# A change to a kernel

A Trainium2 kernel in raw Bass. Each change is traced through the code before it is run; then its result is given, and at the end why.

## The inputs

The reference program's inputs, by name, type and shape:

~~~text
x: float32 [2, 256, 256]
ctx_1024: float32 [2, 4096, 256]
mask_1x1xSxS2_bk1: bool [1, 1, 256, 4096]
L0_xattn_w_q: float32 [256, 256]
L0_xattn_b_q: float32 [256]
L0_xattn_w_k: float32 [256, 256]
L0_xattn_b_k: float32 [256]
L0_xattn_w_v: float32 [256, 256]
L0_xattn_b_v: float32 [256]
L0_xattn_w_o: float32 [256, 256]
L0_xattn_b_o: float32 [256]
L0_attn_Wq: float32 [256, 256]
L0_attn_Wk: float32 [256, 256]
L0_attn_Wv: float32 [512, 256]
L0_attn_Wg: float32 [512, 256]
L0_attn_Wo: float32 [256, 512]
L0_attn_gnorm_w: float32 [128]
L0_ffn_gate_w: float32 [256, 8]
L0_ffn_gate_b: float32 [8]
L0_ffn_expert_w: float32 [8, 256, 256]
L0_ffn_expert_b: float32 [8, 256]
~~~

## The kernel

This version passes the check below. Parts that the changes do not touch are left out, as marked.

~~~python
from contextlib import ExitStack, contextmanager
import numpy as np
import concourse.bass as bass
from concourse import mybir
F32 = mybir.dt.float32
BF16 = mybir.dt.bfloat16
I32 = mybir.dt.int32
U8 = mybir.dt.uint8
U16 = mybir.dt.uint16
ALU = mybir.AluOpType
ACT = mybir.ActivationFunctionType
AXX = mybir.AxisListType.X
AXXY = mybir.AxisListType.XY
P = 128
NB = 2
NQ = 256
D = 256
NKEY = 4096
NBLK = NKEY // P
NH, DK = 16, 16
QT = NQ // P
TT = NB * QT
KIN = D // P
KB = 7
CH = KB * P
HC = CH // 2
G = 4
NG = NH // G
STAGES = NB * NG
E1 = DK + 1
PADV = 32
VROW = NH * E1 + PADV - E1
NCH = 5
W0_OWN = NBLK - KB * (NCH - 1)
K_PART = (0, 1, 2, 0, 1, 0)
Q_PART = (0, 0, 0, 1, 1, 2)
NPROD = len(K_PART)
MROW = NPROD * DK
KROWS = MROW + 3
HF = P // DK
# ... lines 41 to 45 left out
NE = 8
# ... lines 47 to 49 left out
TILES = QT * G
NT = STAGES * TILES
# ... lines 52 to 58 stand in the diff
    for m in range(NT):
        st, i = divmod(m, TILES)
# ... lines 61 to 63 left out
TILE_STEP = tile_steps()
TILES_AT = {n: [m for m in range(NT) if TILE_STEP[m] == n] for n in range(-1, NU)}
# ... lines 66 to 75 stand in the diff
    XB_USES += [("rows", ROWS_AT[n_])] if n_ in ROWS_AT and ROWS_AT[n_] > 1 else []
# ... lines 77 to 90 stand in the diff
         ("y", 2), ("y", 3), ("w", 1), ("n3", 2), ("n3", 3), ("w", 2), ("w", 3)]
SIDES = [("ro", 0), ("ro", 1), ("logit", 0), ("logit", 1), ("bias", 0), ("ro", 2), ("ro", 3), ("bias", 1),
         ("logit", 2), ("logit", 3), ("bias", 2), ("bias", 3)]
TURN_AT = {what: n for n, what in enumerate(TURNS)}
SIDE_AT = {what: n for n, what in enumerate(SIDES)}
TB, SIDE = 0, 2
AT_BANKS = (0, 1, 5, 6)
# ... lines 98 to 101 left out
PAIR_BANKS = (5, 6, 1, 7)
RET_BANKS = (1, 7, 3, 4)
class Chunk:
    def __init__(self, sems, it, loop):
        self.sems, self.it, self.loop = sems, it, loop
    def __getitem__(self, name):
        return self.sems[name]
    def at(self, name, n):
        return self.sems[name], (self.it * PER[name] + n if self.loop else n)
def build(nc, a):
    with ExitStack() as ctx:
# ... lines 113 to 116 left out
        ident = sb("ident", [P, P])
        identb = sb("identb", [P, P], BF16)
        ones = sb("ones", [P, P])
        onesb = sb("onesb", [3, 512], BF16)
        x_in = sb("x_in", [P, TT, D])
        xbo = sb("xbo", [P, TT, D])
        xn = sb("xn", [P, TT, D])
        xnT = sb("xnT", [P, KIN, TT * P])
        wq = sb("wq", [P, KIN, D])
        wk = sb("wk", [P, KIN, D])
        wv = sb("wv", [P, KIN, D])
        wo = sb("wo", [P, KIN, D])
        bq = sb("bq", [P, KIN])
        bq4 = sb("bq4", [P, KIN])
        bk = sb("bk", [P, KIN])
        bv = sb("bv", [P, KIN])
        bo_row = sb("bo_row", [P, D])
# ... lines 134 to 140 left out
        index = sb("index", [1, NCH])
        code = sb("code", [1, 2, NCH])
        blocks = sb("blocks", [P, NBLK])
        flags = sb("flags", [P, 2, NBLK])
        wnd = sb("wnd", [1, 12, NCH])
        first_of = sb("first_of", [1, NCH])
        chunk_list = sb("chunk_list", [1, NCH], I32)
        n_more = sb("n_more", [1, 1], I32)
        only_first = sb("only_first", [1, 1], I32)
        pad_row = sb("pad_row", [1, NCH])
# ... lines 151 to 157 left out
        ctxT = sb("ctxT", [P, NB, KIN, CH])
# ... lines 159 to 162 left out
        kpart = sb("kpart", [P, KIN, 3, CH], BF16)
        kstack = sb("kstack", [P, NB, NH, CH], BF16)
        qstack = sb("qstack", [P, NH, NB, NQ], BF16)
        vals = sb("vals", [P, NB, KB, VROW])
# ... lines 167 to 178 left out
        stats = sb("stats", [P, TT, 6])
# ... lines 180 to 195 left out
        qpart = prob_room[:, 0:KIN * 3 * TT * P // 2].bitcast(BF16).rearrange("p (f c t) -> p f c t", f=KIN, c=3)
        q_rest = prob_room[:, KIN * 3 * TT * P // 2:KIN * 3 * TT * P // 2 + KIN * TT * P].rearrange("p (f t) -> p f t", f=KIN)
        ctx_loop = w_late[:, 0:NB * KIN * CH].rearrange("p (b f k) -> p b f k", b=NB, f=KIN)
# ... lines 199 to 215 left out
        at_tok = late2[:, 0:TT * D].rearrange("p (t c) -> p t c", t=TT)
        y_tok = late2[:, 1024:1024 + TT * NV].rearrange("p (t c) -> p t c", t=TT)
# ... lines 218 to 224 stand in the diff
            dve_post out_written settled windows_added""".split()
        s = {n: sem(n) for n in names}
        mask_loaded = [sem(f"mask_loaded{t}") for t in range(QT)]
        last = Chunk({n: sem(n) for n in PER}, 0, False)
        loop_sems = {n: sem(f"loop_{n}") for n in PER}
        block = ctx.enter_context(nc.Block())
        def settle(eng):
# ... lines 232 to 242 stand in the diff
        def _(sp):
# ... lines 244 to 256 stand in the diff
                sp.dma_start(mask_k[:, :, :], a["maskT"][bass.ds(first * P, CH), :].rearrange("(t p) q -> p t q", p=P)
# ... lines 258 to 312 stand in the diff
            loops_done(sp, more)
            settle(sp)
            load_masks(last, first)
            window(last, True)
            for t in range(TT):
                sp.wait_ge(s["pair_read"], NE * (t + 1))
                sp.dma_start(a["out"][t * P:(t + 1) * P, :], x_in[:, t, :]).then_inc(s["out_written"], 16)
            sp.wait_ge(s["out_written"], 16 * TT)
        @block.gpsimd
        def _(pool):
            constants = ((onesb[:, :], 1.0), (ones[:, :], 1.0), (acc[:, :, :, :], 0.0), (mrun[:, :, :], FLOOR_NEG), (vals[:, :, :, :], 1.0))
# ... lines 324 to 330 stand in the diff
                pool.tensor_copy(pad[:, :], which).then_inc(c["pad_taken"], 1)
                pool.wait_ge(*c.at("pad_taken", 1))
# ... lines 333 to 335 left out
                pool.wait_ge(*c.at("k_cut", 2))
                settle(pool)
                for kt in range(1, KB):
                    keys = slice(kt * P, (kt + 1) * P)
# ... lines 340 to 346 left out
            def window(c, late):
                for st in range(STAGES):
                    pool.wait_ge(*c.at("alpha_ready", st + 1))
                    settle(pool)
                    pool.tensor_tensor(acc[:, st, :, :], acc[:, st, :, :],
                                       alpha[:, st % 4, :].unsqueeze(2).to_broadcast([P, TILES, E1]), ALU.mult).then_inc(c["scaled"], 1)
                    if late and st == 2:
                        pool.wait_ge(s["w_loaded"], 16)
                        pool.wait_ge(s["x_loaded"], 16 * TT)
                        for t in range(TT):
                            pool.tensor_tensor(xbo[:, t, :], x_in[:, t, :], bo_row[:, :], ALU.add).then_inc(s["xbo_ready"], 1)
            with each_window(pool, more) as c:
                hide_rest(c, pads[:, bass.ds(c.it + 1, 1)])
                window(c, False)
                settle(pool)
            hide_rest(last, pads[:, 0:1])
# ... lines 363 to 388 stand in the diff
                if n >= 2:
                    if c.loop:
                        settle(pe)
                    pe.wait_ge(*release(c, *PAIRS[n - 2]))
# ... lines 393 to 442 stand in the diff
                    pe.wait_ge(*c.at("hide_first", 2))
                    if masked:
                        pe.wait_ge(*c.at("hide_rest", 1))
                pair = take_pair(c, "m", m)
                h = G * g + j
                for half_ in range(2):
                    out = bank[:, pair + half_, 0:HC]
                    hides = masked or half_ == 0
                    mm = pe.matmul(out, qstack[0:MROW, h, b, qt * P:(qt + 1) * P], kstack[0:MROW, b, h, half_ * HC:(half_ + 1) * HC],
                                   start=True, stop=not hides, skip_group_check=True)
                    if masked:
                        mm = pe.matmul(out, identb[:, :], hide_q[:, qt, half_ * HC:(half_ + 1) * HC], start=False, stop=True, skip_group_check=True)
                    elif half_ == 0:
                        pe.matmul(out[:, 0:P], identb[:, :], hide_q[:, qt, 0:P], start=False, stop=True, skip_group_check=True)
                mm.then_inc(c["max_ready"], 1)
            def take_last_bank(c, kind, st):
                n = XB_AT[kind, st]
                if n:
                    if c.loop:
                        settle(pe)
                    kind, st = XB_USES[n - 1]
                    pe.wait_ge(*c.at("mrows_ready" if kind == "rows" else "combined", st + 1))
            def turn_rows(c, st):
                pe.wait_ge(*c.at("max_cut", st + 1))
                take_last_bank(c, "rows", st)
                for qt in range(QT):
                    mm = pe.transpose(xbank_b[0:3 * G, qt * P:(qt + 1) * P],
                                      mpart[:, st % 2, qt, :, :].rearrange("p c h -> p (c h)"), identb[:, :])
                mm.then_inc(c["rows_turned"], 1)
            def turn_outputs(c, st):
                pe.wait_ge(*c.at("outT_ready", st + 1))
                take_last_bank(c, "out", st)
                for qt in range(QT):
                    mm = pe.transpose(bank[:, XB, qt * P:(qt + 1) * P], outT[:, st % 2, qt * P:(qt + 1) * P], ident[:, :])
                mm.then_inc(c["out_turned"], 1)
            def scores(c, u, jj, masked):
                st, kt = divmod(u, KB)
                b, g = divmod(st, NG)
                n = 2 * u + jj
# ... lines 482 to 488 stand in the diff
                    h = G * g + 2 * jj + hh
                    mm = pe.matmul(out[:, hh * NQ:(hh + 1) * NQ], kstack[0:KROWS, b, h, kt * P:(kt + 1) * P], qstack[0:KROWS, h, b, :],
                                   start=(hh == 0 or not hides), stop=not hides, skip_group_check=True)
                if hides:
                    mm = pe.matmul(out, identb[:, :], hide_k[:, kt, :].unsqueeze(1).to_broadcast([P, 2, NQ]),
                                   start=False, stop=True, skip_group_check=True)
                mm.then_inc(c["score_ready"], 1)
            def weighted(c, u):
# ... lines 497 to 501 left out
                for j in range(G):
                    e = (G * g + j) * E1
                    mm = pe.matmul(bank[32 * j:32 * j + PADV, OB, 0:NQ], vals[:, b, kt, e:e + PADV],
                                   prob[:, (2 * u + j // 2) % PROBS, (j % 2) * NQ:(j % 2 + 1) * NQ], start=(kt == 0), stop=(kt == KB - 1),
# ... lines 506 to 529 stand in the diff
                    st, kt = divmod(n, KB)
# ... lines 531 to 536 left out
                    if tiles:
                        max_tile(c, tiles.pop(0), masked)
# ... lines 539 to 545 stand in the diff
                    if n in ROWS_AT:
                        turn_rows(c, ROWS_AT[n])
                    if tail and n == AT_TURNED:
                        pe.wait_ge(*c.at("max_read", NT))
# ... lines 550 to 736 left out
            for pr in range(1, 4):
# ... lines 738 to 765 stand in the diff
                act.wait_ge(*c.at("k_ready", n + 1))
                if n >= 2:
                    if c.loop:
                        settle(act)
                    act.wait_ge(*c.at(f"k_stacked{n - 2}", 96))
# ... lines 771 to 794 stand in the diff
                    if c.loop:
                        settle(act)
                    act.wait_ge(*c.at(f"mrows_loaded{st % 2}", 16 * (st // 2)))
                act.copy(mrows[:, st % 2, :], xbank_b[0:3 * G, 0:NQ]).then_inc(c["mrows_ready"], 1)
                act.wait_ge(*c.at("diff_ready", st + 1))
# ... lines 800 to 804 left out
            def outputs_out(c, st):
                act.wait_ge(*c.at("prob_used", KB * (st + 1)))
# ... lines 807 to 810 left out
                act.copy(outT[:, st % 2, :], bank[:, OB, 0:NQ]).then_inc(c["outT_ready"], 1)
            def exps(c, n):
                u, jj = divmod(n, 2)
                act.wait_ge(*c.at("score_ready", n + 1))
                if jj == 0 and u >= 3:
                    if c.loop:
# ... lines 817 to 823 stand in the diff
                assert TURNS[len(takes)] == (kind, t)
                act.wait_ge(s["turned"], len(takes) + 1)
                act.activation(out, src, ACT.Identity if "bias" in how else ACT.Copy, **how).then_inc(s["turn_taken"], 1)
# ... lines 827 to 829 left out
            def take_at(t):
                act.wait_ge(s["turned"], TURN_AT["at", t] + 1)
                act.activation(xnT[:, 0, t * P:(t + 1) * P], bank[:, turn_bank("at", t), 0:P], ACT.Identity, bias=bv[:, 0:1]).then_inc(s["at_half"], 1)
# ... lines 833 to 847 stand in the diff
                    if n and n % KB == 0:
# ... lines 849 to 854 stand in the diff
                        take_at(1)
# ... lines 856 to 860 left out
            def take_v(t):
                act.wait_ge(s["proj_ready"], 3 * t + 2)
                act.copy(v_tok[:, t, :], bank[:, 3, :]).then_inc(s["v_taken"], 1)
# ... lines 864 to 921 left out
        def _(dve):
# ... lines 923 to 928 left out
            def pre(ins, wait=True):
                then("dve_pre", ins, wait)
# ... lines 931 to 942 left out
            def normalize(which, src, tiles, done, between=()):
                t0, m = tiles[0], len(tiles)
                for t in tiles:
                    then(which, dve.bn_aggr(moments[:, t, :], stats[:, t, :]), t == tiles[-1])
                then(which, dve.tensor_scalar(nw[:, 0, 0:m], moments[:, t0:t0 + m, 1], EPS, None, ALU.add))
                rsqrt(which, nw[:, 0, 0:m], nw[:, 1, 0:m], nw[:, 2, 0:m], nw[:, 3, 0:m], between)
                for t in tiles:
                    dve.tensor_scalar(xn[:, t, :], src[:, t, :], moments[:, t, 0:1], nw[:, 3, t - t0:t - t0 + 1],
                                      ALU.subtract, ALU.mult).then_inc(s[done], 1)
            def layernorms(which, src, tiles, done, between=()):
                for t in tiles:
                    then(which, dve.bn_stats(stats[:, t, :], src[:, t, :]), t == tiles[-1])
                normalize(which, src, tiles, done, between)
# ... lines 956 to 961 stand in the diff
            starts = code[:, 1, :]
# ... lines 963 to 968 left out
            pre(dve.tensor_tensor(sums3.rearrange("p (c k) -> p c k", c=NBLK), quads[:, :, 0, :], quads[:, :, 1, :], ALU.add))
# ... lines 970 to 978 stand in the diff
                return row[:, 0:W0_OWN], row[:, W0_OWN:].rearrange("p (w k) -> p w k", k=KB)
            low, rest = windows_of(0)
            pre(dve.tensor_reduce(wnd[:, 0, 0:1], low, AXX, ALU.max), False)
            pre(dve.tensor_reduce(wnd[:, 0, 1:NCH], rest, AXX, ALU.max))
# ... lines 983 to 1006 stand in the diff
                def link(ins, wait=True):
                    done[0] += 1
                    ins.then_inc(c["dve_chain"], 1)
                    if wait:
                        dve.wait_ge(*c.at("dve_chain", done[0]))
                def keys_cut(n):
                    f = n % KIN
                    pair = A0 + 2 * (PAIR_AT["k", n] % 2)
                    rest = k_rest[:, n % 2, :]
                    dve.wait_ge(*c.at("k_hi", n + 1))
# ... lines 1017 to 1032 stand in the diff
                    dve.wait_ge(*c.at("max_ready", m + 1))
                    dve.tensor_reduce(cneg[:, st % 2, i:i + 1], bank[:, pair:pair + 2, 0:HC], AXXY, ALU.max, negate=True).then_inc(c["max_read"], 1)
                    if i == TILES - 1:
                        dve.wait_ge(*c.at("max_read", m + 1))
                        new_maximum(st)
                def new_maximum(st):
# ... lines 1039 to 1045 left out
                    dve.tensor_tensor(mdiff[:, st % 2, :], mnew[:, :], mrun[:, st, :], ALU.subtract).then_inc(c["diff_ready"], 1)
# ... lines 1047 to 1051 left out
                    link(dve.tensor_tensor(mrest[:, :, :], mv, mp[:, :, 0, :], ALU.subtract), wait=False)
                    link(dve.tensor_tensor(mp[:, :, 1, :], mv, mp[:, :, 0, :], ALU.subtract))
                    dve.tensor_tensor(mp[:, :, 2, :], mrest[:, :, :], mp[:, :, 1, :], ALU.subtract).then_inc(c["max_cut"], 1)
                    dve.wait_ge(*c.at("diff_ready", st + 1))
                    link(dve.tensor_copy(mrun[:, st, :], mnew[:, :]))
                def combine(st):
                    dve.wait_ge(*c.at("scaled", st + 1))
                    if c.loop:
                        settle(dve)
                    dve.wait_ge(*c.at("out_turned", st + 1))
# ... lines 1062 to 1081 stand in the diff
                    if n in OUT_AT:
                        combine(OUT_AT[n])
# ... lines 1084 to 1269 left out
~~~

## The check

Each version is built for the chip and then run in the instruction-level simulator with its race detector on. The run must end, and the outputs must be finite and agree with the reference within bounds. A version can fail by a data race, a semaphore race, a deadlock, NaN or inf, wrong values, a read of memory that it has not written, or a refusal by the build. The simulator fills memory that was never written with NaN and refuses most reads of bytes that still belong to an earlier tile.

## Change 1, to the kernel above

~~~diff
--- before.py
+++ after.py
@@ -52,7 +52,7 @@
 NU = STAGES * KB
 NVP = 4
 PROBS = 6
-WARM_UP = 24
+WARM_UP, WARM_AGAIN, WARM_LAST = 12, 6, 12
 FIRST_TILES = 12
 def tile_steps():
     out = []
@@ -66,10 +66,12 @@
 LAST_TILE = [TILE_STEP[st * TILES + TILES - 1] for st in range(STAGES)]
 ROWS_AT = {LAST_TILE[st] + 3: st for st in range(1, STAGES)}
 OUT_AT = {KB * (st + 1) + 1: st for st in range(STAGES - 1)}
-FIRST = [("k", 0), ("q", 0), ("k", 1)] + [("m", m) for m in range(8)] + [("k", 2), ("m", 8), ("m", 9), ("k", 3)]
-PAIRS = FIRST + [("m", m) for m in range(10, NT)]
+LATER = {4: ("k", 3), 14: ("v", 0), 18: ("v", 1)}
+PAIRS = [("k", 0), ("k", 1)] + [("m", m) for m in range(8)] + [("k", 2)] + [("m", m) for m in range(8, FIRST_TILES)]
+for n_ in range(NU):
+    PAIRS += [("m", m) for m in TILES_AT[n_]] + ([LATER[n_]] if n_ in LATER else [])
 PAIR_AT = {what: n for n, what in enumerate(PAIRS)}
-A0, S0, OB, XB = 0, 4, 6, 7
+A0, QB, S0, OB, XB = 0, 2, 4, 6, 7
 XB_USES = [("rows", 0), ("rows", 1)]
 for n_ in range(NU):
     XB_USES += [("out", OUT_AT[n_])] if n_ in OUT_AT else []
@@ -77,14 +79,14 @@
 XB_USES += [("out", STAGES - 1)]
 XB_AT = {what: n for n, what in enumerate(XB_USES)}
 AT_TURNED = 46
-DVE_CHAIN = 6 + 5 * STAGES
-PER = {"k_ready": 4, "k_hi": 4, "k_taken": 4, "k_cut": 4, "xnT_ready": 1, "xnT_evac": 2, "q_ready": KIN, "q_hi": KIN,
-       "q_taken": KIN, "q_cut": KIN, "v_ready": 8, "v_evac": 8, "max_ready": NT, "max_read": NT, "diff_ready": STAGES,
+DVE_CHAIN = 5 * STAGES
+PER = {"k_ready": 4, "k_hi": 4, "k_taken": 4, "k_mid": 4, "k_cut": 4, "v_ready": NVP + 2, "v_evac": NVP + 2,
+       "max_ready": NT, "max_read": NT, "diff_ready": STAGES,
        "max_cut": STAGES, "alpha_ready": STAGES, "rows_turned": STAGES, "mrows_ready": STAGES, "score_ready": 2 * NU,
        "prob_ready": 2 * NU, "prob_used": NU, "outT_ready": STAGES, "out_turned": STAGES, "scaled": STAGES,
        "combined": STAGES, "hide_first": 2, "hide_rest": 1, "pad_taken": 1, "masks_loaded": 32, "ctx_loaded0": 16, "ctx_loaded1": 16,
        "mrows_loaded0": 8 * STAGES, "mrows_loaded1": 8 * STAGES,
-       "k_stacked0": 96, "k_stacked1": 96, "k_stacked2": 96, "k_stacked3": 96, "q_stacked0": 96, "q_stacked1": 96,
+       "k_stacked0": 96, "k_stacked1": 96, "k_stacked2": 96, "k_stacked3": 96,
        "dve_chain": DVE_CHAIN}
 TURNS = [("at", 0), ("at", 1), ("n2", 0), ("n2", 1), ("at", 2), ("at", 3), ("qk", 0), ("n2", 2), ("qk", 1),
          ("n2", 3), ("qk", 2), ("qk", 3), ("y", 0), ("y", 1), ("n3", 0), ("n3", 1), ("w", 0),
@@ -218,7 +220,7 @@
         bank = ctx.enter_context(nc.psum_tensor("bank", [P, 8, 512], F32))
         xbank_b = bank[:, XB, :].bitcast(BF16)
         names = """x_loaded index_loaded wk_loaded wq_loaded wv_loaded w_loaded wo_loaded late_loaded const_ready ident_ready ones_loaded
-            wq_ready dve_pre xn_ready seen_ready seen_summed list_ready clear_ready pad_ready pad_spread pad_copied
+            bias_loaded wq_ready xnT_ready xnT_evac q_ready q_hi q_taken q_mid q_cut q_stacked0 q_stacked1 rest_ready dve_pre xn_ready seen_ready seen_summed list_ready clear_ready pad_ready pad_spread pad_copied
             xbo_ready at_ready at_half o_ready x1_taken n2_ready n3_ready turned turn_taken
             proj_ready v_taken tanh_ready rope_read rope_ready gated_ready att_ready att_done ret_ready
             sq_ready y_ready side_ready side_taken neg_max exp_ready w_ready pair_ready pair_read
@@ -232,11 +234,10 @@
             eng.sem_inc(s["settled"], 1)
         @contextmanager
         def each_window(eng, count):
-            with eng.Fori(0, 2) as twos:
-                with eng.If(twos * 2 < count):
-                    with eng.Fori(0, 2) as ones_:
-                        with eng.If(twos * 2 + ones_ < count):
-                            yield Chunk(loop_sems, twos * 2 + ones_, True)
+            with eng.If(count > 0):
+                with eng.Fori(0, NCH - 1) as it:
+                    with eng.If(it < count):
+                        yield Chunk(loop_sems, it, True)
         def loops_done(eng, count):
             eng.wait_ge(s["windows_added"], count + 1)
         @block.sync
@@ -244,13 +245,16 @@
             for t in range(QT):
                 sp.dma_start(mask_all[:, t, :], a["mask"][t * P:(t + 1) * P, :]).then_inc(mask_loaded[t], 16)
             sp.dma_start(index[:, :], a["index"]).then_inc(s["index_loaded"], 16)
+            sp.dma_start(bq[:, :], a["bq"]).then_inc(s["bias_loaded"], 16)
+            sp.dma_start(bk[:, :], a["bk"]).then_inc(s["bias_loaded"], 16)
+            sp.dma_start(wk[:, :, :], a["wk"].rearrange("(c p) n -> p c n", p=P)).then_inc(s["wk_loaded"], 16)
             sp.wait_ge(s["const_ready"], 1)
             sp.dma_start(kstack[MROW:KROWS, :, :, :].rearrange("r b h k -> r (b h k)").rearrange("r (n k) -> r n k", k=512),
                          onesb[:, :].unsqueeze(1).to_broadcast([3, NB * NH * CH // 512, 512])).then_inc(s["ones_loaded"], 16)
-            def load_ctx(c, first, tile):
-                for b in range(NB):
-                    sp.dma_start(tile[:, b, :, :], a["ctxT"][b, :, bass.ds(first * P, CH)].rearrange("(f p) k -> p f k", p=P)
-                                 ).then_inc(c[f"ctx_loaded{b}"], 16)
+            sp.dma_start(wv[:, :, :], a["wv"].rearrange("(c p) n -> p c n", p=P)).then_inc(s["wv_loaded"], 16)
+            def load_ctx(c, b, first, tile):
+                sp.dma_start(tile[:, b, :, :], a["ctxT"][b, :, bass.ds(first * P, CH)].rearrange("(f p) k -> p f k", p=P)
+                             ).then_inc(c[f"ctx_loaded{b}"], 16)
             def load_masks(c, first):
                 sp.dma_start(mask_q[:, :, :], a["mask"][:, bass.ds(first * P, CH)].rearrange("(t p) k -> p t k", p=P)
                              ).then_inc(c["masks_loaded"], 16)
@@ -258,55 +262,67 @@
                              ).then_inc(c["masks_loaded"], 16)
             def stack_keys(c, n):
                 b, f = divmod(n, KIN)
-                sp.wait_ge(*c.at("k_cut", n + 1))
-                for i, part in enumerate(K_PART):
-                    sp.dma_start(kstack[DK * i:DK * (i + 1), b, f * HF:(f + 1) * HF, :], kpart[:, f, part, :]).then_inc(c[f"k_stacked{n}"], 16)
-            def stack_queries(c, f):
-                sp.wait_ge(*c.at("q_cut", f + 1))
-                for i, part in enumerate(Q_PART):
-                    sp.dma_start(qstack[DK * i:DK * (i + 1), f * HF:(f + 1) * HF, :, :].rearrange("r h b q -> r h (b q)"),
-                                 qpart[:, f, part, :]).then_inc(c[f"q_stacked{f}"], 16)
+                for part, ready in enumerate(("k_hi", "k_mid", "k_cut")):
+                    sp.wait_ge(*c.at(ready, n + 1))
+                    for i in range(NPROD):
+                        if K_PART[i] == part:
+                            sp.dma_start(kstack[i:MROW:NPROD, b, f * HF:(f + 1) * HF, :], kpart[:, f, part, :]).then_inc(c[f"k_stacked{n}"], 16)
+            def stack_queries(f):
+                for part, ready in enumerate(("q_hi", "q_mid", "q_cut")):
+                    sp.wait_ge(s[ready], f + 1)
+                    for i in range(NPROD):
+                        if Q_PART[i] == part:
+                            sp.dma_start(qstack[i:MROW:NPROD, f * HF:(f + 1) * HF, :, :].rearrange("r h b q -> r h (b q)"),
+                                         qpart[:, f, part, :]).then_inc(s[f"q_stacked{f}"], 16)
             def load_rows(c, st):
                 b, g = divmod(st, NG)
                 sp.wait_ge(*c.at("mrows_ready", st + 1))
                 sp.dma_start(qstack[MROW:KROWS, G * g:G * g + G, b, :], mrows[:, st % 2, :]).then_inc(c[f"mrows_loaded{st % 2}"], 16)
             def window(c, late):
                 stack_keys(c, 0)
-                stack_queries(c, 0)
                 stack_keys(c, 1)
-                stack_queries(c, 1)
                 if late:
                     sp.dma_start(w_ret[:, :, :], a["w_ret"].rearrange("(c p) n -> p c n", p=P)).then_inc(s["late_loaded"], 16)
                     sp.dma_start(w_reto[:, :, :], a["w_reto"].rearrange("(c p) n -> p c n", p=P)).then_inc(s["late_loaded"], 16)
                 load_rows(c, 0)
                 stack_keys(c, 2)
+                load_rows(c, 1)
                 stack_keys(c, 3)
-                load_rows(c, 1)
+                load_rows(c, 2)
                 if late:
+                    sp.dma_start(wo[:, :, :], a["wo"].rearrange("(c p) n -> p c n", p=P)).then_inc(s["wo_loaded"], 16)
+                    sp.dma_start(bv[:, :], a["bv"]).then_inc(s["wo_loaded"], 16)
                     sp.dma_start(w_gate[:, :, :], a["w_gate"].rearrange("(c p) n -> p c n", p=P)).then_inc(s["late_loaded"], 16)
                     sp.dma_start(b_exp[:, :], a["b_exp"]).then_inc(s["late_loaded"], 16)
                     sp.dma_start(rope[:, :, :, :], a["rope"]).then_inc(s["late_loaded"], 16)
                     sp.dma_start(decay[:, :, :], a["decay"]).then_inc(s["late_loaded"], 16)
                     sp.dma_start(gn[:, :], a["gn"].rearrange("(p a) -> p a", a=1)).then_inc(s["late_loaded"], 16)
                     sp.dma_start(gb_row[:, :], a["gb"].rearrange("(a n) -> a n", a=1).to_broadcast([P, NE])).then_inc(s["late_loaded"], 16)
+                load_rows(c, 3)
+                load_rows(c, 4)
+                if late:
                     sp.wait_ge(*c.at("k_taken", 4))
-                    sp.wait_ge(*c.at("v_evac", 8))
+                    sp.wait_ge(*c.at("v_evac", NVP + 2))
                     sp.dma_start(w_exp[0], a["w_exp"][:, 0:P, :].rearrange("e p n -> p e n")).then_inc(s["late_loaded"], 16)
                     sp.wait_ge(*c.at("k_stacked2", 96))
                     sp.wait_ge(*c.at("k_stacked3", 96))
                     sp.dma_start(w_exp[1], a["w_exp"][:, P:2 * P, :].rearrange("e p n -> p e n")).then_inc(s["late_loaded"], 16)
-                for st in range(2, STAGES):
+                for st in range(5, STAGES):
                     load_rows(c, st)
             sp.wait_ge(s["list_ready"], 1)
             first = sp.value_load(chunk_list[0:1, 0:1], min_val=0, max_val=NBLK - KB)
-            load_ctx(last, first, ctxT)
-            sp.wait_ge(s["list_ready"], 3)
+            load_ctx(last, 0, first, ctxT)
+            stack_queries(0)
+            load_ctx(last, 1, first, ctxT)
+            stack_queries(1)
+            sp.wait_ge(s["rest_ready"], 1)
             more = sp.value_load(n_more[0:1, 0:1], min_val=0, max_val=NCH - 1)
             with each_window(sp, more) as c:
                 loops_done(sp, c.it)
                 settle(sp)
                 nxt = sp.value_load(chunk_list[0:1, bass.ds(c.it + 1, 1)], min_val=0, max_val=NBLK - KB)
-                load_ctx(c, nxt, ctx_loop)
+                for b in range(NB):
+                    load_ctx(c, b, nxt, ctx_loop)
                 load_masks(c, nxt)
                 window(c, False)
                 settle(sp)
@@ -324,7 +340,7 @@
             for where, value in constants:
                 pool.memset(where, value).then_inc(s["const_ready"], 1)
             pool.wait_ge(s["const_ready"], 5)
-            pool.wait_ge(s["list_ready"], 3)
+            pool.wait_ge(s["list_ready"], 2)
             more = pool.value_load(n_more[0:1, 0:1], min_val=0, max_val=NCH - 1)
             pool.wait_ge(s["pad_copied"], 1)
             def hide_rest(c, which):
@@ -363,26 +379,40 @@
             window(last, True)
         @block.tensor
         def _(pe):
+            def warm_up(count):
+                for _ in range(count):
+                    pe.matmul(bank[:, A0 + 1, 0:P], ones[:, :], ones[:, :], start=True, stop=True)
             pe.wait_ge(s["const_ready"], 2)
-            pe.wait_ge(s["ident_ready"], 16 + 1)
-            for _ in range(WARM_UP):
-                pe.matmul(bank[:, OB, 0:P], ident[:, :], ident[:, :], start=True, stop=True)
+            warm_up(WARM_UP)
+            pe.wait_ge(s["ident_ready"], 16)
+            for t in range(TT):
+                pe.wait_ge(s["xn_ready"], t + 1)
+                for f in range(KIN):
+                    mm = pe.transpose(bank[:, S0 + f, t * P:(t + 1) * P], xn[:, t, f * P:(f + 1) * P], ident[:, :])
+            mm.then_inc(s["xnT_ready"], 1)
+            warm_up(WARM_AGAIN)
+            pe.wait_ge(s["wq_ready"], 2)
+            pe.wait_ge(s["xnT_evac"], KIN)
+            def queries(f):
+                for i in range(KIN):
+                    mm = pe.matmul(bank[:, QB + f, :], wq[:, i, f * P:(f + 1) * P], xnT[:, i, :], start=(i == 0), stop=(i == KIN - 1))
+                mm.then_inc(s["q_ready"], 1)
+            queries(0)
             pe.wait_ge(s["seen_ready"], 2)
             pe.matmul(bank[0:1, XB, 0:2 * NBLK], ones[:, 0:1], flags[:, :, :].rearrange("p a b -> p (a b)"),
                       start=True, stop=True).then_inc(s["seen_summed"], 1)
-            for _ in range(WARM_UP):
-                pe.matmul(bank[:, OB, 0:P], ident[:, :], ident[:, :], start=True, stop=True)
-            pe.wait_ge(s["list_ready"], 3)
+            queries(1)
+            pe.wait_ge(s["list_ready"], 2)
             more = pe.value_load(n_more[0:1, 0:1], min_val=0, max_val=NCH - 1)
+            pe.wait_ge(s["pad_ready"], 1)
+            pe.matmul(bank[:, OB, 0:NCH], ones[0:1, :], pad_row[:, :], start=True, stop=True).then_inc(s["pad_spread"], 1)
             pe.wait_ge(s["clear_ready"], 1)
             clear = pe.value_load(only_first[0:1, 0:1], min_val=0, max_val=1)
-            pe.wait_ge(s["pad_ready"], 1)
-            pe.matmul(bank[:, OB, 0:NCH], ones[0:1, :], pad_row[:, :], start=True, stop=True).then_inc(s["pad_spread"], 1)
             def release(c, kind, n):
                 if kind == "k":
                     return c.at("k_taken", n + 1)
-                if kind == "q":
-                    return c.at("q_taken", KIN)
+                if kind == "v":
+                    return c.at("v_evac", NVP + n + 1)
                 return c.at("max_read", n + 1)
             def take_pair(c, kind, n):
                 n = PAIR_AT[kind, n]
@@ -393,50 +423,39 @@
                 return A0 + 2 * (n % 2)
             def keys(c, n, tile):
                 b, f = divmod(n, KIN)
-                pe.wait_ge(s["wk_loaded"], 32)
+                pe.wait_ge(s["wk_loaded"], 16)
                 pe.wait_ge(*c.at(f"ctx_loaded{b}", 16))
                 pair = take_pair(c, "k", n)
+                if n == 1:
+                    pe.wait_ge(s["q_taken"], KIN)
                 for h in range(2):
                     for i in range(KIN):
                         mm = pe.matmul(bank[:, pair + h, 0:HC], wk[:, i, f * P:(f + 1) * P], tile[:, b, i, h * HC:(h + 1) * HC],
                                        start=(i == 0), stop=(i == KIN - 1))
                 mm.then_inc(c["k_ready"], 1)
-            def queries(c):
-                for t in range(TT):
-                    pe.wait_ge(s["xn_ready"], t + 1)
-                    for f in range(KIN):
-                        mm = pe.transpose(bank[:, S0 + f, t * P:(t + 1) * P], xn[:, t, f * P:(f + 1) * P], ident[:, :])
-                mm.then_inc(c["xnT_ready"], 1)
-                pe.wait_ge(s["wq_ready"], 1)
-                pair = take_pair(c, "q", 0)
-                pe.wait_ge(*c.at("xnT_evac", KIN))
-                for f in range(KIN):
+            def value_blocks(c, b, blocks, out, tile):
+                for k in blocks:
                     for i in range(KIN):
-                        mm = pe.matmul(bank[:, pair + f, :], wq[:, i, f * P:(f + 1) * P], xnT[:, i, :], start=(i == 0), stop=(i == KIN - 1))
-                    mm.then_inc(c["q_ready"], 1)
+                        mm = pe.matmul(out[:, (k - blocks[0]) * D:(k - blocks[0] + 1) * D], tile[:, b, i, k * P:(k + 1) * P], wv[:, i, :],
+                                       start=(i == 0), stop=(i == KIN - 1))
+                mm.then_inc(c["v_ready"], 1)
             def values(c, n, tile):
-                b, k2 = divmod(n, NVP)
-                pe.wait_ge(*c.at(f"ctx_loaded{b}", 16))
                 if n == 0:
                     pe.wait_ge(s["wv_loaded"], 16)
+                    pe.wait_ge(s["xnT_evac"], KIN)
                 if n >= 2:
-                    if c.loop:
-                        settle(pe)
                     pe.wait_ge(*c.at("v_evac", n - 1))
-                for k in range(2 * k2, min(2 * k2 + 2, KB)):
-                    for i in range(KIN):
-                        mm = pe.matmul(bank[:, S0 + n % 2, (k % 2) * D:(k % 2 + 1) * D], tile[:, b, i, k * P:(k + 1) * P], wv[:, i, :],
-                                       start=(i == 0), stop=(i == KIN - 1))
-                mm.then_inc(c["v_ready"], 1)
+                value_blocks(c, 0, range(2 * n, min(2 * n + 2, KB)), bank[:, S0 + n % 2, :], tile)
+            def later_values(c, n, tile):
+                pair = take_pair(c, "v", n)
+                value_blocks(c, 1, range(4 * n, min(4 * n + 4, KB)), bank[:, pair:pair + 2, :].rearrange("p b k -> p (b k)"), tile)
             def max_tile(c, m, masked):
                 st, i = divmod(m, TILES)
                 b, g = divmod(st, NG)
                 qt, j = divmod(i, G)
                 if i == 0:
+                    pe.wait_ge(s[f"q_stacked{g // 2}"], 96)
                     pe.wait_ge(*c.at(f"k_stacked{2 * b + g // 2}", 96))
-                    if c.loop:
-                        settle(pe)
-                    pe.wait_ge(*c.at(f"q_stacked{g // 2}", 96))
                     if c.loop:
                         settle(pe)
                 if m == 0:
@@ -482,7 +501,7 @@
                 if n >= 2:
                     pe.wait_ge(*c.at("prob_ready", n - 1))
                 else:
-                    pe.wait_ge(*c.at("v_evac", 2 * NVP))
+                    pe.wait_ge(*c.at("v_evac", NVP))
                 out = bank[:, S0 + jj, :]
                 hides = masked or kt == 0
                 for hh in range(2):
@@ -506,24 +525,20 @@
                                    tile_position=(0, 32 * j), skip_group_check=True)
                 mm.then_inc(c["prob_used"], 1)
             def window(c, tile, masked, tail):
+                if tail:
+                    warm_up(WARM_LAST)
                 keys(c, 0, tile)
-                queries(c)
                 keys(c, 1, tile)
                 values(c, 0, tile)
                 values(c, 1, tile)
-                for n in range(4):
-                    max_tile(c, 2 * n, masked)
-                    max_tile(c, 2 * n + 1, masked)
-                    values(c, 2 + n, tile)
-                values(c, 6, tile)
+                values(c, 2, tile)
+                values(c, 3, tile)
+                for m in range(8):
+                    max_tile(c, m, masked)
+                keys(c, 2, tile)
                 turn_rows(c, 0)
-                keys(c, 2, tile)
-                max_tile(c, 8, masked)
-                max_tile(c, 9, masked)
-                values(c, 7, tile)
-                keys(c, 3, tile)
-                max_tile(c, 10, masked)
-                max_tile(c, 11, masked)
+                for m in range(8, FIRST_TILES):
+                    max_tile(c, m, masked)
                 pe.wait_ge(s["pad_copied"], 1)
                 pe.wait_ge(s["ones_loaded"], 16)
                 for n in range(NU):
@@ -539,7 +554,12 @@
                     scores(c, n, 1, masked)
                     for m in tiles:
                         max_tile(c, m, masked)
+                    if n in LATER:
+                        kind, i = LATER[n]
+                        (keys if kind == "k" else later_values)(c, i, tile)
                     if n:
+                        if n == NU // NB + 1:
+                            pe.wait_ge(*c.at("v_evac", NVP + 2))
                         weighted(c, n - 1)
                     if n in OUT_AT:
                         turn_outputs(c, OUT_AT[n])
@@ -738,28 +758,27 @@
                 pair(3, pr)
         @block.scalar
         def _(act):
-            for t in range(TT):
-                act.dma_start(x_in[:, t, :], a["x"][t * P:(t + 1) * P, :]).then_inc(s["x_loaded"], 16)
+            act.dma_start(x_in[:, :, :], a["x"].rearrange("(t p) c -> p t c", p=P)).then_inc(s["x_loaded"], 16)
             act.dma_start(ident[:, :], a["ident"]).then_inc(s["ident_ready"], 16)
-            act.dma_start(bk[:, :], a["bk"]).then_inc(s["wk_loaded"], 16)
-            act.dma_start(wk[:, :, :], a["wk"].rearrange("(c p) n -> p c n", p=P)).then_inc(s["wk_loaded"], 16)
-            act.dma_start(bq[:, :], a["bq"]).then_inc(s["wq_loaded"], 16)
             act.dma_start(wq[:, :, :], a["wq"].rearrange("(c p) n -> p c n", p=P)).then_inc(s["wq_loaded"], 16)
-            act.dma_start(wv[:, :, :], a["wv"].rearrange("(c p) n -> p c n", p=P)).then_inc(s["wv_loaded"], 16)
+            act.dma_start(bo_row[:, :], a["bo"].rearrange("(a n) -> a n", a=1).to_broadcast([P, D])).then_inc(s["w_loaded"], 16)
             act.wait_ge(s["ident_ready"], 16)
             act.copy(identb[:, :], ident[:, :]).then_inc(s["ident_ready"], 1)
-            act.dma_start(bo_row[:, :], a["bo"].rearrange("(a n) -> a n", a=1).to_broadcast([P, D])).then_inc(s["w_loaded"], 16)
-            act.dma_start(wo[:, :, :], a["wo"].rearrange("(c p) n -> p c n", p=P)).then_inc(s["wo_loaded"], 16)
-            act.dma_start(bv[:, :], a["bv"]).then_inc(s["wo_loaded"], 16)
-            act.wait_ge(s["wq_loaded"], 32)
+            act.wait_ge(s["bias_loaded"], 32)
+            act.wait_ge(s["wq_loaded"], 16)
             act.mul(bq4[:, :], bq[:, :], DK ** -0.5).then_inc(s["wq_ready"], 1)
             act.mul(wq[:, :, :], wq[:, :, :], DK ** -0.5).then_inc(s["wq_ready"], 1)
             act.wait_ge(s["wq_ready"], 2)
+            act.wait_ge(s["xnT_ready"], 1)
+            for f in range(KIN):
+                act.copy(xnT[:, f, :], bank[:, S0 + f, :]).then_inc(s["xnT_evac"], 1)
+            for f in range(KIN):
+                act.wait_ge(s["q_ready"], f + 1)
+                act.activation(qpart[:, f, 0, :], bank[:, QB + f, :], ACT.Identity, bias=bq4[:, f:f + 1]).then_inc(s["q_hi"], 1)
             act.wait_ge(s["pad_spread"], 1)
             act.copy(pads[:, :], bank[:, OB, 0:NCH]).then_inc(s["pad_copied"], 1)
-            act.wait_ge(s["list_ready"], 3)
+            act.wait_ge(s["list_ready"], 2)
             more = act.value_load(n_more[0:1, 0:1], min_val=0, max_val=NCH - 1)
-            act.wait_ge(s["wk_loaded"], 32)
             act.wait_ge(s["const_ready"], 5)
             def keys_high(c, n):
                 f = n % KIN
@@ -771,24 +790,20 @@
                 pair = A0 + 2 * (PAIR_AT["k", n] % 2)
                 act.activation(kpart[:, f, 0, :].rearrange("p (h k) -> p h k", h=2), bank[:, pair:pair + 2, 0:HC], ACT.Identity,
                                bias=bk[:, f:f + 1]).then_inc(c["k_hi"], 1)
-            def queries_high(c):
-                act.wait_ge(*c.at("xnT_ready", 1))
-                for f in range(KIN):
-                    act.copy(xnT[:, f, :], bank[:, S0 + f, :]).then_inc(c["xnT_evac"], 1)
-                pair = A0 + 2 * (PAIR_AT["q", 0] % 2)
-                for f in range(KIN):
-                    act.wait_ge(*c.at("q_ready", f + 1))
-                    act.activation(qpart[:, f, 0, :], bank[:, pair + f, :], ACT.Identity, bias=bq4[:, f:f + 1]).then_inc(c["q_hi"], 1)
             def hide_first(c):
                 act.wait_ge(*c.at("masks_loaded", 32))
                 act.activation(hide_q[:, :, 0:P], mask_q[:, :, 0:P], ACT.Copy, scale=HIDDEN).then_inc(c["hide_first"], 1)
                 act.activation(hide_k[:, 0, :], mask_k[:, 0, :], ACT.Copy, scale=HIDDEN).then_inc(c["hide_first"], 1)
             def values_out(c, n):
-                b, k2 = divmod(n, NVP)
-                nk = min(2, KB - 2 * k2)
                 act.wait_ge(*c.at("v_ready", n + 1))
-                act.copy(vals[:, b, 2 * k2:2 * k2 + nk, 0:NH * E1].rearrange("p k (h e) -> p k h e", e=E1)[:, :, :, 0:DK],
-                         bank[:, S0 + n % 2, 0:nk * D].rearrange("p (k h d) -> p k h d", k=nk, h=NH)).then_inc(c["v_evac"], 1)
+                if n < NVP:
+                    b, blocks, src = 0, range(2 * n, min(2 * n + 2, KB)), bank[:, S0 + n % 2, :]
+                else:
+                    pair = A0 + 2 * (PAIR_AT["v", n - NVP] % 2)
+                    b, blocks, src = 1, range(4 * (n - NVP), min(4 * (n - NVP) + 4, KB)), bank[:, pair:pair + 2, :].rearrange("p b k -> p (b k)")
+                nk = len(blocks)
+                act.copy(vals[:, b, blocks[0]:blocks[0] + nk, 0:NH * E1].rearrange("p k (h e) -> p k h e", e=E1)[:, :, :, 0:DK],
+                         src[:, 0:nk * D].rearrange("p (k h d) -> p k h d", k=nk, h=NH)).then_inc(c["v_evac"], 1)
             def rows_out(c, st):
                 act.wait_ge(*c.at("rows_turned", st + 1))
                 if st >= 2:
@@ -817,7 +832,8 @@
                         settle(act)
                     act.wait_ge(*c.at("prob_used", u - 2))
                 if n == 0:
-                    act.wait_ge(*c.at("q_stacked1", 96))
+                    act.wait_ge(s["q_stacked0"], 96)
+                    act.wait_ge(s["q_stacked1"], 96)
                 act.activation(prob[:, n % PROBS, :], bank[:, S0 + jj, :], ACT.Exp).then_inc(c["prob_ready"], 1)
             takes = []
             def take_turn(kind, t, out, src, **how):
@@ -833,15 +849,12 @@
                 take_turn("at", t, xnT[:, 1, t * P:(t + 1) * P], bank[:, turn_bank("at", t), P:2 * P], bias=bv[:, 1:2])
             def window(c, tail):
                 keys_high(c, 0)
-                queries_high(c)
                 keys_high(c, 1)
                 hide_first(c)
-                for n in range(7):
+                for n in range(NVP):
                     values_out(c, n)
+                keys_high(c, 2)
                 rows_out(c, 0)
-                keys_high(c, 2)
-                values_out(c, 7)
-                keys_high(c, 3)
                 for n in range(NU):
                     exps(c, 2 * n)
                     exps(c, 2 * n + 1)
@@ -849,6 +862,9 @@
                         outputs_out(c, n // KB - 1)
                     if n in ROWS_AT:
                         rows_out(c, ROWS_AT[n])
+                    if n - 1 in LATER:
+                        kind, i = LATER[n - 1]
+                        (keys_high if kind == "k" else values_out)(c, i if kind == "k" else NVP + i)
                     if tail and n == AT_TURNED + 1:
                         act.wait_ge(s["wo_loaded"], 32)
                         take_at(0)
@@ -956,6 +972,8 @@
                 dve.wait_ge(s[done], tiles[-1] + 1)
             dve.sem_inc(s["windows_added"], 1)
             pre(dve.memset(wnd[:, :, :], 1.0), False)
+            dve.wait_ge(s["x_loaded"], 16)
+            layernorms("dve_pre", x_in, range(TT), "xn_ready")
             dve.wait_ge(s["index_loaded"], 16)
             pre(dve.tensor_scalar(code[:, 0, :], index[:, :], float(KB), float(W0_OWN + 1 - KB), ALU.mult, ALU.add))
             pre(dve.tensor_scalar(code[:, 1, :], code[:, 0, :], 1.0, None, ALU.max))
@@ -970,9 +988,6 @@
             pre(dve.tensor_reduce(blocks[:, :], sums3.rearrange("p (c k) -> p c k", c=NBLK), AXX, ALU.add))
             dve.tensor_scalar(flags[:, 0, :], blocks[:, :], ALL_HIDDEN - 0.5, None, ALU.is_lt).then_inc(s["seen_ready"], 1)
             dve.tensor_scalar(flags[:, 1, :], blocks[:, :], 0.5, None, ALU.is_gt).then_inc(s["seen_ready"], 1)
-            dve.wait_ge(s["x_loaded"], 16 * TT)
-            for t in range(TT):
-                pre(dve.bn_stats(stats[:, t, :], x_in[:, t, :]), t == TT - 1)
             dve.wait_ge(s["seen_summed"], 1)
             def windows_of(kind):
                 row = bank[0:1, XB, kind * NBLK:(kind + 1) * NBLK]
@@ -983,24 +998,32 @@
             pre(dve.scalar_tensor_tensor(wnd[:, 1, :], wnd[:, 0, :], 0.5, starts, ALU.is_gt, ALU.mult))
             pre(dve.tensor_reduce(first_of[:, 0:1], wnd[:, 1, :], AXX, ALU.max))
             dve.tensor_scalar(chunk_list[:, 0:1], first_of[:, 0:1], 1.0, 0.0, ALU.subtract, ALU.max).then_inc(s["list_ready"], 1)
-            for r in range(1, NCH):
-                pre(dve.scalar_tensor_tensor(wnd[:, 1 + r, :], wnd[:, r, :], first_of[:, r - 1:r], wnd[:, r, :], ALU.is_lt, ALU.mult))
-                pre(dve.tensor_reduce(first_of[:, r:r + 1], wnd[:, 1 + r, :], AXX, ALU.max))
-            dve.tensor_scalar(chunk_list[:, 1:NCH], first_of[:, 1:NCH], 1.0, 0.0, ALU.subtract, ALU.max).then_inc(s["list_ready"], 1)
-            pre(dve.tensor_scalar(wnd[:, 7, 0:NCH - 1], first_of[:, 1:NCH], 0.5, None, ALU.is_gt))
-            pre(dve.tensor_reduce(wnd[:, 11, 0:1], wnd[:, 7, 0:NCH - 1], AXX, ALU.add))
-            dve.tensor_copy(n_more[:, :], wnd[:, 11, 0:1]).then_inc(s["list_ready"], 1)
-            normalize("dve_pre", x_in, range(TT), "xn_ready")
+            pre(dve.tensor_scalar(wnd[:, 7, :], wnd[:, 0, :], 0.5, None, ALU.is_gt))
+            pre(dve.tensor_reduce(wnd[:, 11, 0:1], wnd[:, 7, :], AXX, ALU.add))
+            pre(dve.tensor_scalar(wnd[:, 11, 1:2], wnd[:, 11, 0:1], 1.0, 0.0, ALU.subtract, ALU.max))
+            dve.tensor_copy(n_more[:, :], wnd[:, 11, 1:2]).then_inc(s["list_ready"], 1)
+            dve.scalar_tensor_tensor(pad_row[:, :], index[:, :], wnd[:, 11, 1:2], wnd[:, 7, 0:1].to_broadcast([1, NCH]),
+                                     ALU.is_equal, ALU.mult).then_inc(s["pad_ready"], 1)
             low, rest = windows_of(1)
             pre(dve.tensor_reduce(wnd[:, 8, 1:NCH], rest[:, :, 1:KB], AXX, ALU.max))
             pre(dve.scalar_tensor_tensor(wnd[:, 9, :], starts, first_of[:, 0:1], wnd[:, 8, :], ALU.is_equal, ALU.mult))
             pre(dve.tensor_reduce(wnd[:, 10, 0:1], wnd[:, 9, :], AXX, ALU.max))
             dve.tensor_scalar(only_first[:, :], wnd[:, 10, 0:1], 0.5, None, ALU.is_lt).then_inc(s["clear_ready"], 1)
-            dve.tensor_scalar(pad_row[:, :], first_of[:, :], 1.0, None, ALU.is_equal).then_inc(s["pad_ready"], 1)
-            dve.wait_ge(s["list_ready"], 3)
+            dve.wait_ge(s["wq_ready"], 1)
+            for f in range(KIN):
+                dve.wait_ge(s["q_hi"], f + 1)
+                dve.scalar_tensor_tensor(q_rest[:, f, :], bank[:, QB + f, :], bq4[:, f:f + 1], qpart[:, f, 0, :],
+                                         ALU.add, ALU.subtract).then_inc(s["q_taken"], 1)
+                dve.wait_ge(s["q_taken"], f + 1)
+                dve.tensor_copy(qpart[:, f, 1, :], q_rest[:, f, :]).then_inc(s["q_mid"], 1)
+                dve.wait_ge(s["q_mid"], f + 1)
+                dve.tensor_tensor(qpart[:, f, 2, :], q_rest[:, f, :], qpart[:, f, 1, :], ALU.subtract).then_inc(s["q_cut"], 1)
+            for r in range(1, NCH):
+                pre(dve.scalar_tensor_tensor(wnd[:, 1 + r, :], wnd[:, r, :], first_of[:, r - 1:r], wnd[:, r, :], ALU.is_lt, ALU.mult))
+                pre(dve.tensor_reduce(first_of[:, r:r + 1], wnd[:, 1 + r, :], AXX, ALU.max))
+            dve.tensor_scalar(chunk_list[:, 1:NCH], first_of[:, 1:NCH], 1.0, 0.0, ALU.subtract, ALU.max).then_inc(s["rest_ready"], 1)
+            dve.wait_ge(s["list_ready"], 2)
             more = dve.value_load(n_more[0:1, 0:1], min_val=0, max_val=NCH - 1)
-            dve.wait_ge(s["wk_loaded"], 32)
-            dve.wait_ge(s["wq_ready"], 2)
             dve.wait_ge(s["const_ready"], 5)
             def window(c, tail):
                 done = [0]
@@ -1017,16 +1040,9 @@
                     dve.scalar_tensor_tensor(rest.rearrange("p (h k) -> p h k", h=2), bank[:, pair:pair + 2, 0:HC], bk[:, f:f + 1],
                                              kpart[:, f, 0, :].rearrange("p (h k) -> p h k", h=2), ALU.add, ALU.subtract).then_inc(c["k_taken"], 1)
                     dve.wait_ge(*c.at("k_taken", n + 1))
-                    link(dve.tensor_copy(kpart[:, f, 1, :], rest))
+                    dve.tensor_copy(kpart[:, f, 1, :], rest).then_inc(c["k_mid"], 1)
+                    dve.wait_ge(*c.at("k_mid", n + 1))
                     dve.tensor_tensor(kpart[:, f, 2, :], rest, kpart[:, f, 1, :], ALU.subtract).then_inc(c["k_cut"], 1)
-                def queries_cut(f):
-                    pair = A0 + 2 * (PAIR_AT["q", 0] % 2)
-                    dve.wait_ge(*c.at("q_hi", f + 1))
-                    dve.scalar_tensor_tensor(q_rest[:, f, :], bank[:, pair + f, :], bq4[:, f:f + 1], qpart[:, f, 0, :],
-                                             ALU.add, ALU.subtract).then_inc(c["q_taken"], 1)
-                    dve.wait_ge(*c.at("q_taken", f + 1))
-                    link(dve.tensor_copy(qpart[:, f, 1, :], q_rest[:, f, :]))
-                    dve.tensor_tensor(qpart[:, f, 2, :], q_rest[:, f, :], qpart[:, f, 1, :], ALU.subtract).then_inc(c["q_cut"], 1)
                 def take_maximum(m):
                     st, i = divmod(m, TILES)
                     pair = A0 + 2 * (PAIR_AT["m", m] % 2)
@@ -1062,20 +1078,17 @@
                     dve.tensor_tensor(acc[:, st, :, :], acc[:, st, :, :],
                                       bank[:, XB, 0:NQ].rearrange("p (i e) -> p i e", e=PADV)[:, :, 0:E1], ALU.add).then_inc(c["combined"], 1)
                 keys_cut(0)
-                queries_cut(0)
-                queries_cut(1)
                 keys_cut(1)
                 for m in range(8):
                     take_maximum(m)
                 keys_cut(2)
-                take_maximum(8)
-                take_maximum(9)
-                keys_cut(3)
-                take_maximum(10)
-                take_maximum(11)
+                for m in range(8, FIRST_TILES):
+                    take_maximum(m)
                 for n in range(NU):
                     for m in TILES_AT[n]:
                         take_maximum(m)
+                    if n in LATER and LATER[n][0] == "k":
+                        keys_cut(LATER[n][1])
                     if tail and n == AT_TURNED - 3:
                         dve.wait_ge(*c.at("combined", NG))
                         attention_tokens(0)
~~~

### Trace

1. The diff, hunk by hunk.
 - Constants: `WARM_UP, WARM_AGAIN, WARM_LAST = 12, 6, 12`.
 - `LATER`, `PAIRS`: keys 3 and two value groups move into the NU loop, and queries leave the pair queue. `QB = 2`.
 - `PER`: q_* and xnT_* leave, `k_mid` joins, v_* becomes NVP + 2 = 6.
 - Names: `bias_loaded`, `q_mid`, `rest_ready` and others added.
 - `each_window`: one `Fori` over NCH - 1 = 4.
 - sync: bq, bk, wk, wv, wo and bv loads move here. `kstack`/`qstack` rows interleave with step 6. Row loads are reordered.
 - pool: `list_ready` wait drops to 2.
 - tensor: warm-ups in bank 1, transposes in banks 4 and 5, queries in banks 2 and 3 before the windows, later values in pairs.
 - scalar: x arrives in one DMA. Query evacuation moves before the windows, and `values_out` is split.
 - vector: layernorm first, `n_more` from the count of nonzero windows, query cut before the windows, list remainder later.

2. Pair order. `PAIRS` is k0, k1, m0..m7, k2, m8..m11, then per step the tiles and any `LATER` entry. The PE emits `keys 0`, `keys 1`, eight `max_tile`, `keys 2`, four `max_tile`, then in each step the tiles and the later item. k0 has index 0 (banks 0, 1), k1 index 1 (banks 2, 3), m0 index 2 and waits for `k_taken` 1, k2 index 10 and waits for PAIRS[8] = m6, `max_read` 7. m9 at index 12 waits for k2, `k_taken` 3. DVE runs `keys_cut(2)` after eight maxima and ACT runs `keys_high(2)` before `rows_out(c, 0)`, so these orders agree.

3. Do the queries in banks 2 and 3 collide with k1? `keys` adds `pe.wait_ge(s["q_taken"], KIN)` at n == 1. The second `q_taken` comes from the DVE read of bank 3, itself after `q_hi` 2, the ACT read. Both readers are finished by that wait.

4. Stacked rows. `kstack[i:MROW:NPROD, ...]` with i = 0 names partitions 0, 6, ..., 90: 16 rows, and i = 5 ends at 95. `qstack` uses the same i, so product i of dimension r sits on row 6r + i in both, and the 96-row contraction is a permutation of the old one. The partition step is in dim 0. Part 0 has K indices 0 and 3, part 1 has 1 and 4, part 2 has 2 and 5: six DMAs, 96 counts. For Q: 3 + 2 + 1 = 6, also 96.

5. Biases. `bias_loaded` gets 16 from bq and 16 from bk; ACT waits for 32 before `bq4`. DVE reads `bk` and `bq4` after `wq_ready` 1, which follows ACT's wait for 32. PE needs only wk, and `wk_loaded` now receives 16 and is waited at 16.

6. `identb`. The PE wait falls from `16 + 1` to 16, while `identb` is produced by the ACT copy that adds the 1. Is it ready before `max_tile`? PE later waits for `wq_ready` 2, increments from ACT instructions queued after that copy. The Trainium skill states that the ScalarE queue is strict FIFO, though it gives no explicit sentence that a later increment publishes an earlier write. This is a possible ordering complaint, less than certain.

7. Values. Batch 0 gives four `v_ready`, blocks 0-1, 2-3, 4-5, 6. Later values give blocks 0-3 (4 * 256 = 1024 columns, two banks) and 4-6 (768 columns). Each 256-column matmul stays in one bank. Total 6 = NVP + 2. ACT evacuates at steps 15 and 19 because `n - 1 in LATER`. Batch 1 `weighted` starts when n = 29, after the wait at n == NU // NB + 1 = 29 (NU = 56). That count is reachable.

8. List. `wnd[:, 7, :]` is 1 per nonzero window, summed and reduced by 1, floored at 0. `list_ready` gets 2 increments and every printed wait asks for 2 or 1. Sync needs entries 1 onward and waits for `rest_ready` 1, made by the write of `chunk_list[:, 1:NCH]`. Names and counts match.

9. The x load. Before, four DMAs ran: `for t in range(TT): act.dma_start(x_in[:, t, :], ...).then_inc(s["x_loaded"], 16)`, giving 16 * 4 = 64. Now a single `act.dma_start(x_in[:, :, :], ...).then_inc(s["x_loaded"], 16)` gives 16. TT = NB * QT = 4. The Trainium skill's DMA page says a DMA with a completion increment of 16 totals 16 whatever engines it uses, so this one transfer, with `.then_inc(s["x_loaded"], 16)`, does not supply 64.

10. Who waits on it? DVE is changed to `dve.wait_ge(s["x_loaded"], 16)`. The pool `window(c, late)` still holds, at st == 2, `pool.wait_ge(s["x_loaded"], 16 * TT)`. No hunk covers that line: the pool hunk ends at old line 330, the next begins at 363, and their offsets (+16 at both ends) leave the lines between unchanged. The wait therefore asks for 64 with the semaphore at 16.

11. Is it reached? `window(last, True)` on pool runs unconditionally. At st = 0 and 1 it scales after `alpha_ready` 1 and 2, then at st = 2 issues its `scaled` increment and enters the late branch. `w_loaded` receives 16 from `bo_row` and passes. `x_loaded` stays at 16 against 64. No printed line adds more, and the old four DMAs accounted exactly for 64.

12. Consequence. Pool never issues the `xbo_ready` adds nor the scaling for st = 3. DVE `combine(3)` waits for `scaled` 4 and never passes; the output DMAs wait on `pair_read`, which cannot come. The run stops with pool, DVE, PE and ACT blocked.

13. Remaining places. The tail warm-up writes bank 1, where the last reader in a loop window is DVE. The PE's wait between the loops and the tail is in left-out lines and is not judged. Pad spreading in bank 6 is covered by `pad_copied` before `weighted`.

14. Weighing. The pool wait for 64 on a semaphore that stops at 16 is certain on every schedule and every input. The `identb` ordering in step 6 would be met earlier but is only a possibility, since both writes pass through ACT's FIFO. The forecast is a hang in the last window, at pool stage 2.

Verdict before the run: it deadlocks (chance of passing: 3 in 100).

### Result

The version deadlocked.

~~~text
DeadlockException: Deadlock detected!
simulate(): machine quiescent with 36 timeline(s) still parked — deadlock:
  core 0 I-307: parked on SemWait { wait: SyncWait { sync_type: semaphore, id: 178, ant_name: Some("mrows_ready"), wait_mode: sem_ge_imm, wait_value: Some(6), wait_reg: None }, receive_overhead_ns: 0 }
  core 0 I-4214: parked on SemWait { wait: SyncWait { sync_type: semaphore, id: 173, ant_name: Some("max_read"), wait_mode: sem_ge_imm, wait_value: Some(49), wait_reg: None }, receive_overhead_ns: 29 }
  core 0 I-461: parked on SemWait { wait: SyncWait { sync_type: semaphore, id: 100, ant_name: Some("x_loaded"), wait_mode: sem_ge_imm, wait_value: Some(64), wait_reg: None }, receive_overhead_ns: 35 }
[cut]
~~~

## Trying a fix

Steps 9 to 12 found it. The `x_loaded` line, with wait value 64, is Pool's `16 * TT`; the single load supplies 16. `max_read` 49 and `mrows_ready` 6 fit the stalled `combine(3)`. The listing is cut. Pool must ask for 16, as DVE does.

~~~diff
--- before.py
+++ after.py
@@ -369,5 +369,5 @@
                     if late and st == 2:
                         pool.wait_ge(s["w_loaded"], 16)
-                        pool.wait_ge(s["x_loaded"], 16 * TT)
+                        pool.wait_ge(s["x_loaded"], 16)
                         for t in range(TT):
                             pool.tensor_tensor(xbo[:, t, :], x_in[:, t, :], bo_row[:, :], ALU.add).then_inc(s["xbo_ready"], 1)
~~~

One transfer fills all of `x_in`, and its full count is 16, so the new wait still covers every row that the `xbo` adds read. Pool can then scale stage 3 and release `combine(3)`. The code behind that point, the attention tail and the output, has not yet run in this version, and much of it is left out. A second fault could show there, but the printed counts agree. Chance of passing: 85 in 100.

The patched version passed the check.

The run confirms that Pool's wait was the only fault this check met, and that the tail the hang had hidden passes; the patched version was not run on a chip. The patch cures the fault: 16 is the full count of the single load, so the adds into `xbo` still wait for all of `x_in`. It takes back no part of the change. The printed code shows no other `x_loaded` wait to mend.

## Why change 1 failed

The deciding rule comes from the code: a wait must not exceed the sum of the increments that can reach its semaphore. Before the change each token tile had its own DMA, so the increments and Pool's wait both scaled with `TT` and agreed. A chip would hang too (not run), because nothing else printed raises `x_loaded`.

The trace in hindsight. The verdict was right, and steps 9 to 11 decided it.

Step 4 is false in one place. "Part 0 has K indices 0 and 3, part 1 has 1 and 4, part 2 has 2 and 5" does not match `K_PART = (0, 1, 2, 0, 1, 0)`: part 0 has 0, 3 and 5, part 1 has 1 and 4, part 2 has 2. The total is still 3 + 2 + 1 = 6 DMAs and 96 counts.

The `identb` doubt of step 6 is settled for the checker: the patched version keeps the lowered wait and passed. Its chip side is not run. Step 13 left the tail warm-up unjudged because of left-out lines; the patched version passed with that warm-up in place.

To carry over. When a change alters the increments that a semaphore receives, as when several DMAs are merged into one, add up the new increments and compare them with every wait on that semaphore on every engine, including waits in late branches that the diff does not touch.
